# Start-up reordering across Pool, Scalar and Vector: finer waits on the staged second weight, weight statistics and first-batch work moved, query-norm step issued earlier

A Trainium2 kernel in raw Bass, reviewed for correctness before it was run.

## The reference

~~~python
import numpy as np
import jax
import jax.numpy as jnp
def _softmax(x, axis=-1):
    return jax.nn.softmax(x, axis=axis)
def _gelu(x):
    return jax.nn.gelu(x, approximate=True)
def _silu(x):
    return jax.nn.silu(x)
def _sigmoid(x):
    return jax.nn.sigmoid(x)
def _layernorm(x, axis=-1, eps=1e-05):
    m = jnp.mean(x, axis=axis, keepdims=True)
    v = jnp.var(x, axis=axis, keepdims=True)
    return (x - m) / jnp.sqrt(v + eps)
def _scatter_add(tgt, idx, src, axis=0):
    return tgt.at[idx].add(src)
def _segment_sum(src, seg, n):
    return jax.ops.segment_sum(src, seg, n)
kernel_name = 'mk_xattn_ffn_d1_seqx_r4_453614'
def setup_inputs(seed: int=0):
    np.random.seed(seed)
    _w = jnp.asarray
    def _rec_inputs():
        import jax
        import jax.numpy as jnp
        _rk = jax.random.key(seed)
        x = -0.000125 + 0.9999 * jax.random.normal(jax.random.fold_in(_rk, 1), (8, 512, 512), jnp.float32)
        _lenS = 512 - jax.random.randint(jax.random.fold_in(_rk, 7), (8,), 0, max(1, 512 // 4) + 1, jnp.int32)
        _lenS2 = 64 - jax.random.randint(jax.random.fold_in(_rk, 8), (8,), 0, max(1, 64 // 4) + 1, jnp.int32)
        _ctx_2048P = jax.random.normal(jax.random.fold_in(_rk, 11), (8, 16, 512), jnp.float32)
        _ctx_2048c = jax.random.dirichlet(jax.random.fold_in(_rk, 511), 0.3 * jnp.ones((16,), jnp.float32), (8, 64))
        _ctx_2048t = jnp.einsum('bsk,bkd->bsd', _ctx_2048c, _ctx_2048P)
        _ctx_2048t = _ctx_2048t * jax.lax.rsqrt(jnp.mean(jnp.square(_ctx_2048t)) + 1e-12) * 0.953939
        ctx_2048 = -0.000514642 + 1.00011 * (_ctx_2048t + 0.3 * jax.random.normal(jax.random.fold_in(_rk, 611), (8, 64, 512), jnp.float32))
        _validS = jnp.arange(512)[None, :] < _lenS[:, None]
        _validS2 = jnp.arange(64)[None, :] < _lenS2[:, None]
        _causal = jnp.tril(jnp.ones((512, 512), dtype=bool))
        mask_BxS2_bk0 = jnp.logical_not(jnp.broadcast_to(_validS2[:, :], (8, 64)))
        return (x, ctx_2048, mask_BxS2_bk0)
    x, ctx_2048, mask_BxS2_bk0 = _rec_inputs()
    def _L0_xattn_setup():
        import jax, jax.numpy as jnp
        import numpy as np
        key = jax.random.key(seed)
        k1, k2, k3 = jax.random.split(key, 3)
        B, S, D, M = (8, 512, 512, 128)
        hidden_states = jax.random.normal(k1, (B, S, D), dtype=jnp.float32)
        memory_tokens = jax.random.normal(k2, (B, M, D), dtype=jnp.float32)
        memory_mask = jax.random.randint(k3, (B, M), 0, 2).astype(jnp.bool_)
        return {'hidden_states': hidden_states, 'memory_tokens': memory_tokens, 'memory_mask': memory_mask}
    _L0_xattn_all = _L0_xattn_setup()
    _L0_xattn_in = {k: v for k, v in _L0_xattn_all.items() if k in ()}
    del _L0_xattn_all
    def _L0_ffn_setup():
        import jax, jax.numpy as jnp
        import numpy as np
        EPS = 1e-08
        def _rmsnorm(x, g):
            return g * (x * jax.lax.rsqrt(jnp.mean(x * x, axis=-1, keepdims=True) + EPS))
        def _act_quant(x):
            scale = 127.0 / jnp.clip(jnp.max(jnp.abs(x), axis=-1, keepdims=True), 0.0001, None)
            y = jnp.clip(jnp.round(x * scale), -128, 127) / scale
            return x + jax.lax.stop_gradient(y - x)
        def _ternary_quant(w):
            s = jnp.mean(jnp.abs(w))
            wq = jnp.round(jnp.tanh(w / (s + EPS))) * jnp.arctanh(s)
            return w + jax.lax.stop_gradient(wq - w)
        def _linear_bit(x, w, g):
            xq = _act_quant(_rmsnorm(x, g))
            wq = _ternary_quant(w)
            return jnp.einsum('bsd,od->bso', xq, wq)
        key = jax.random.key(seed)
        k = jax.random.split(key, 4)
        B, S, D, H = (4, 512, 512, 2048)
        std_up = float(np.sqrt(2.0 / (D + H)))
        std_dn = float(np.sqrt(2.0 / (H + D)))
        return {'x': jax.random.normal(k[0], (B, S, D), dtype=jnp.float32), 'w1': jax.random.normal(k[1], (H, D), dtype=jnp.float32) * std_up, 'g1': jnp.ones((D,), dtype=jnp.float32), 'w2': jax.random.normal(k[2], (H, D), dtype=jnp.float32) * std_up, 'g2': jnp.ones((D,), dtype=jnp.float32), 'w3': jax.random.normal(k[3], (D, H), dtype=jnp.float32) * std_dn, 'g3': jnp.ones((H,), dtype=jnp.float32)}
    _L0_ffn_all = _L0_ffn_setup()
    _L0_ffn_in = {k: v for k, v in _L0_ffn_all.items() if k in ('w1', 'g1', 'w2', 'g2', 'w3', 'g3')}
    del _L0_ffn_all
    return {'x': x, 'ctx_2048': ctx_2048, 'mask_BxS2_bk0': mask_BxS2_bk0, 'L0_ffn_w1': _L0_ffn_in['w1'], 'L0_ffn_g1': _L0_ffn_in['g1'], 'L0_ffn_w2': _L0_ffn_in['w2'], 'L0_ffn_g2': _L0_ffn_in['g2'], 'L0_ffn_w3': _L0_ffn_in['w3'], 'L0_ffn_g3': _L0_ffn_in['g3']}
def reference(x, ctx_2048, mask_BxS2_bk0, L0_ffn_w1, L0_ffn_g1, L0_ffn_w2, L0_ffn_g2, L0_ffn_w3, L0_ffn_g3):
    import jax
    import jax.numpy as jnp
    def _L0_xattn_ref(hidden_states, memory_tokens, memory_mask):
        import jax, jax.numpy as jnp
        import numpy as np
        B, S, D = hidden_states.shape
        scale = 1.0 / jnp.sqrt(jnp.asarray(D, hidden_states.dtype))
        scores = jnp.einsum('bsd,bmd->bsm', hidden_states, memory_tokens) * scale
        neg_inf = jnp.asarray(-1e+30, scores.dtype)
        scores = jnp.where(memory_mask[:, None, :], scores, neg_inf)
        attn = jax.nn.softmax(scores, axis=-1)
        readout = jnp.einsum('bsm,bmd->bsd', attn, memory_tokens)
        valid_b = jnp.any(memory_mask, axis=-1)
        out = jnp.where(valid_b[:, None, None], readout, jnp.zeros_like(readout))
        return out
    def _L0_ffn_ref(x, w1, g1, w2, g2, w3, g3):
        import jax, jax.numpy as jnp
        import numpy as np
        EPS = 1e-08
        def _rmsnorm(x, g):
            return g * (x * jax.lax.rsqrt(jnp.mean(x * x, axis=-1, keepdims=True) + EPS))
        def _act_quant(x):
            scale = 127.0 / jnp.clip(jnp.max(jnp.abs(x), axis=-1, keepdims=True), 0.0001, None)
            y = jnp.clip(jnp.round(x * scale), -128, 127) / scale
            return x + jax.lax.stop_gradient(y - x)
        def _ternary_quant(w):
            s = jnp.mean(jnp.abs(w))
            wq = jnp.round(jnp.tanh(w / (s + EPS))) * jnp.arctanh(s)
            return w + jax.lax.stop_gradient(wq - w)
        def _linear_bit(x, w, g):
            xq = _act_quant(_rmsnorm(x, g))
            wq = _ternary_quant(w)
            return jnp.einsum('bsd,od->bso', xq, wq)
        swish = jax.nn.silu(_linear_bit(x, w1, g1))
        x_v = _linear_bit(x, w2, g2)
        h = swish * x_v
        return _linear_bit(h, w3, g3)
    x = x + _L0_xattn_ref(_layernorm(x, axis=-1), ctx_2048, mask_BxS2_bk0)
    x = x + _L0_ffn_ref(_layernorm(x, axis=-1), L0_ffn_w1, L0_ffn_g1, L0_ffn_w2, L0_ffn_g2, L0_ffn_w3, L0_ffn_g3)
    return x
_drawn_inputs = setup_inputs
def setup_inputs(seed=0):
    import zlib
    import numpy as np
    out = dict(_drawn_inputs(seed))
    spreads = {'L0_ffn_g1': (1.0, 0.2), 'L0_ffn_g2': (1.0, 0.2), 'L0_ffn_g3': (1.0, 0.2)}
    factors = {}
    for name, (base, spread) in spreads.items():
        noise = np.random.default_rng([zlib.crc32(name.encode()), seed]).standard_normal(out[name].shape)
        drawn = base * np.exp(spread * noise) if base else spread * noise
        out[name] = jnp.asarray(drawn.astype(out[name].dtype))
    for name, factor in factors.items():
        out[name] = (out[name] * factor).astype(out[name].dtype)
    return out
~~~

## The kernel before

This version passed the check below.

Parts that the change does not touch are left out, as marked.

~~~python
from contextlib import ExitStack
import concourse.bass as bass
from concourse import mybir
ALU = mybir.AluOpType
ACT = mybir.ActivationFunctionType
AX_X = mybir.AxisListType.X
F32 = mybir.dt.float32
BF16 = mybir.dt.bfloat16
I16 = mybir.dt.int16
U8 = mybir.dt.uint8
P = 128
NEG = 1e30
LN_EPS = 1e-5
RMS_EPS = 1e-8
ACT_MAX_FLOOR = 1e-4
QMAX = 127.0
MAGIC = 1.5 * 2.0 ** 23
CODE = 0x4000
def bit_ffn_xattn(nc, x, xT, ctx_rows, mask, maskT, w1T, w2T, w3T, g1, g2, g3, out):
    B, S, D = x.shape
    M = ctx_rows.shape[1]
    H = g3.shape[0]
    KD = D // P
    KH = H // P
    TPB = S // P
    NT = B * TPB
    NCH = 4
    CH = H // NCH
    HB = 8
    HALF = HB * P
    NHALF = H // HALF
    WC = 4
    WN = D * H // P // WC
    SPLIT = B // 2
    assert CH == 512 and KD * 2 == HB and TPB == 4 and 2 * M == P and D == 512
    with ExitStack() as ctx:
        def sb(name, shape, dt=F32):
            return ctx.enter_context(nc.sbuf_tensor(name, shape, dt))
        def ps(name, shape, dt=F32):
            return ctx.enter_context(nc.psum_tensor(name, shape, dt))
        def sem(name):
            return ctx.enter_context(nc.semaphore(name))
        X = sb("X", [P, NT * D])
        stageA = X[:, SPLIT * TPB * D:]
        stageB = sb("stageB", [P, KD * H])
        W1q = sb("W1q", [P, NCH, KD, CH], BF16)
        W2q = sb("W2q", [P, NCH, KD, CH], BF16)
        W3q = sb("W3q", [P, KH, D], BF16)
        xTs = sb("xTs", [P, KD, TPB, P])
# ... lines 50 to 80 left out
        identb = sb("identb", [P, P], BF16)
        wabs = sb("wabs", [P, 3, WC])
        wsum = sb("wsum", [P, 3])
        ws = sb("ws", [P, 3])
# ... lines 85 to 104 left out
        NZ = 4
# ... lines 106 to 109 left out
        sg = [sb(f"sg{i}", [P, CH]) for i in range(2)]
        hp, gh, v3 = (stageB[:, i * H:(i + 1) * H] for i in range(3))
        q3T = stageB[:, 3 * H:3 * H + H // 2].bitcast(BF16).rearrange("p (k q) -> p k q", q=P)
        hss = sb("hss", [P, NHALF])
        hm = sb("hm", [P, NCH])
        hs1 = sb("hs1", [P, 1])
        hm1 = sb("hm1", [P, 1])
# ... lines 117 to 125 left out
        T = ps("T", [P, HB, P], BF16)
        DN = ps("DN", [P, D])
        R = [ps(f"R{i}", [P, D]) for i in range(2)]
# ... lines 129 to 145 left out
        s_w2_abs = sem("w2_abs")
        s_w3_abs = sem("w3_abs")
        s_w_tot = sem("w_tot")
        s_w_totred = sem("w_totred")
# ... lines 150 to 152 left out
        s_w1_tanh = sem("w1_tanh")
        s_w2_tanh = sem("w2_tanh")
        s_w3_tanh = sem("w3_tanh")
        s_w1_q = sem("w1_q")
        s_w2_q = sem("w2_q")
        s_w3_q = sem("w3_q")
        s_coef_step = sem("coef_step")
# ... lines 160 to 196 left out
        s_q12_made = sem("q12_made")
        s_up1_ps = sem("up1_ps")
        s_up2_ps = sem("up2_ps")
        s_silu_made = sem("silu_made")
# ... lines 201 to 218 left out
        s_stored = sem("stored")
        w_in = [[sem(f"w{i + 1}_in_{k}") for k in range(WC)] for i in range(3)]
        def xtile(t):
            return X[:, bass.ds(t * D, D)]
# ... lines 223 to 228 left out
        def batches(eng, slot):
            def four(b, **kw):
                for j in range(TPB):
                    slot(b, j, **kw)
            four(0, first=True, attn=True, prep=True)
            with eng.Fori(1, B - 2) as b:
                four(b, attn=True, prep=True)
            four(B - 2, attn=True)
            four(B - 1, last=True)
        def later(t, n=1):
            return not (isinstance(t, int) and t < n)
        @block.sync
        def _(sp):
# ... lines 242 to 269 left out
            load_x(0)
            for k in range(WC):
                load_w(stageA, w1T, k, w_in[0][k])
            load_ctxr(0)
            for i, g in enumerate((g1, g2)):
                sp.dma_start(g12b[:, i, :], g.partition_broadcast(P)).then_inc(s_gains_in, 16)
            for k in range(WC):
                load_w(stageB[:, :], w2T, k, w_in[1][k])
            load_ctxc(1)
            load_xT(1)
            load_x(1)
            sp.dma_start(g3b[:, :], g3.partition_broadcast(P)).then_inc(s_gain3_in, 16)
            load_ctxr(1)
            for k in range(WC):
                sp.wait_ge(s_w1_q, k + 1)
                load_w(stageA, w3T, k, w_in[2][k])
                if k < SPLIT - 2:
                    load_x(k + 2)
            sp.wait_ge(s_w3_q, WC)
            for a in range(SPLIT, B):
                load_x(a)
            def slot(b, j, first=False, last=False, attn=False, prep=False):
                if not (first and j < 2):
                    if j < 2:
                        store(b - 1, j + TPB - 2, b * TPB + j - 2)
# ... lines 295 to 307 left out
        def _(pool):
# ... lines 309 to 315 left out
            pool.wait_ge(s_const_mhalf, 1)
            def attention(a):
                pool.wait_ge(s_x_mv, a + 1)
                pool.nop(nofuse=True)
                nc.gpsimd.tensor_scalar(xve[:, :], xmv[:, :, 1], 1.0, LN_EPS, ALU.mult, ALU.add).then_inc(s_x_ve, 1)
                pool.wait_ge(s_x_ve, a + 1)
                if later(a):
                    pool.wait_ge(s_prob_made, TPB * a)
                nc.gpsimd.tensor_tensor(xrs[:, :], xve[:, :], mhalf[:, :], ALU.pow).then_inc(s_x_rs, 1)
                pool.wait_ge(s_x_rs, a + 1)
                pool.nop(nofuse=True)
                nc.gpsimd.tensor_scalar(rs[:, :], xrs[:, :], float(D) ** -0.5, 0.0, ALU.mult, ALU.add).then_inc(s_rs_made, 1)
            def stage_a_mean(t, j):
                pool.wait_ge(s_x1_made, t + 1)
                if later(t):
                    pool.wait_ge(s_a_ga, 2 * t)
                pool.nop(nofuse=True)
                nc.gpsimd.tensor_scalar(anm[:, :], x1sum[:, j:j + 1], -1.0 / D, 0.0, ALU.mult, ALU.add).then_inc(s_a_nm, 1)
            def stage_a_root(t):
                pool.wait_ge(s_a_vs, t + 1)
                pool.nop(nofuse=True)
                nc.gpsimd.tensor_scalar(avk[:, :], avs[:, :], (1.0 + RMS_EPS) / D, RMS_EPS * LN_EPS,
                                        ALU.mult, ALU.add).then_inc(s_a_vk, 1)
                pool.wait_ge(s_a_vk, t + 1)
                if later(t):
                    pool.wait_ge(s_a_f, t)
                nc.gpsimd.tensor_tensor(ak[:, :], avk[:, :], mhalf[:, 0:1], ALU.pow).then_inc(s_a_k, 1)
            def stage_a_worth(t, z):
                pool.wait_ge(s_a_max, t + 1)
                if later(t, NZ):
                    pool.wait_ge(s_silu_made, NCH * (t - NZ + 1))
                nc.gpsimd.tensor_tensor(asc[z][:, :], aa[z % 2][:, :], wc[:, 0:2], ALU.mult).then_inc(s_a_sc, 1)
                pool.wait_ge(s_a_sc, t + 1)
                pool.nop(nofuse=True)
                nc.gpsimd.tensor_scalar(asq[z][:, :], asc[z][:, 1:2], asc[z][:, 1:2], 1.0 / H, ALU.mult, ALU.mult)\
                    .then_inc(s_a_sq, 1)
            def round_12(t):
                pool.wait_ge(s_a_f, t + 1)
                if later(t):
                    pool.wait_ge(s_t12_ps, t)
                pool.nop(nofuse=True)
                for i in range(2):
                    nc.gpsimd.tensor_scalar(v12[:, i, :], ga[:, i, :], af[:, i:i + 1], MAGIC + CODE,
                                            ALU.mult, ALU.add).then_inc(s_v12_made, 1)
            def gain_3(t, n):
                pool.wait_ge(s_hp_made, NCH * t + n + 1)
                if later(t):
                    pool.wait_ge(s_v3_made, NHALF * (t - 1) + n * NHALF // NCH + 1)
                part = slice(n * CH, (n + 1) * CH)
                nc.gpsimd.tensor_tensor(gh[:, part], hp[:, part], g3b[:, part], ALU.mult).then_inc(s_gh_made, 1)
            def stage_h_root(t, z):
                pool.wait_ge(s_sq_made, NHALF * (t + 1))
                nc.gpsimd.tensor_tensor(hs1[:, :], hss[:, 0:1], hss[:, 1:2], ALU.add).then_inc(s_h_sum, 1)
                pool.wait_ge(s_h_sum, t + 1)
                pool.nop(nofuse=True)
                nc.gpsimd.tensor_scalar(hve[:, :], hs1[:, :], asq[z][:, :], RMS_EPS, ALU.mult, ALU.add).then_inc(s_h_ve, 1)
                pool.wait_ge(s_h_ve, t + 1)
                nc.gpsimd.tensor_tensor(hk[:, :], hve[:, :], mhalf[:, 0:1], ALU.pow).then_inc(s_h_k, 1)
            def round_3(t):
                pool.wait_ge(s_h_f, t + 1)
                for h in range(NHALF):
                    if later(t):
                        pool.wait_ge(s_t3_ps, NHALF * (t - 1) + h + 1)
                    pool.nop(nofuse=True)
                    nc.gpsimd.tensor_scalar(v3[:, h * HALF:(h + 1) * HALF], gh[:, h * HALF:(h + 1) * HALF],
                                            hf[:, :], MAGIC + CODE, ALU.mult, ALU.add).then_inc(s_v3_made, 1)
            steps = [0]
            def step(ins):
                steps[0] += 1
                ins.then_inc(s_coef_step, 1)
                pool.wait_ge(s_coef_step, steps[0])
            def arctanh_series(i):
                cols = slice(i, i + 1)
                sv, r, sq = ws[:, cols], ser[:, cols], sqr[:, cols]
                pool.wait_ge(s_w_mean, i + 1)
                nc.gpsimd.tensor_scalar(arg[:, 0, cols], sv, 1.0, 1.0, ALU.mult, ALU.add).then_inc(s_coef_arg, 1)
                nc.gpsimd.tensor_scalar(arg[:, 1, cols], sv, -1.0, 1.0, ALU.mult, ALU.add).then_inc(s_coef_arg, 1)
                step(nc.gpsimd.tensor_tensor(sq, sv, sv, ALU.mult))
                step(nc.gpsimd.tensor_scalar(r, sq, 1.0 / 17, 1.0 / 15, ALU.mult, ALU.add))
                for k in range(13, 0, -2):
                    step(nc.gpsimd.tensor_scalar(r, r, sq, 1.0 / k, ALU.mult, ALU.add))
                step(nc.gpsimd.tensor_scalar(low[:, cols], sv, 0.25, 1.0, ALU.is_lt, ALU.mult))
                step(nc.gpsimd.tensor_scalar(r, r, sv, low[:, cols], ALU.mult, ALU.mult))
                step(nc.gpsimd.tensor_scalar(high[:, cols], low[:, cols], -0.5, 0.5, ALU.mult, ALU.add))
            def arctanh_choice(c0, c1, n):
                cols = slice(c0, c1)
                r = ser[:, cols]
                pool.wait_ge(s_coef_ln, n)
                step(nc.gpsimd.tensor_tensor(lns[:, 0, cols], lns[:, 0, cols], lns[:, 1, cols], ALU.subtract))
                step(nc.gpsimd.tensor_tensor(high[:, cols], high[:, cols], lns[:, 0, cols], ALU.mult))
                step(nc.gpsimd.tensor_tensor(r, r, high[:, cols], ALU.add))
                nc.gpsimd.tensor_scalar(wc[:, cols], r, 1.0 / QMAX, 0.0, ALU.mult, ALU.add).then_inc(s_coef_ready, 1)
                pool.wait_ge(s_coef_ready, n)
            attention(0)
            arctanh_series(0)
            stage_a_mean(0, 0)
            stage_a_root(0)
            stage_a_mean(1, 1)
            round_12(0)
            arctanh_series(1)
            arctanh_choice(0, 2, 1)
            stage_a_worth(0, 0)
            stage_a_root(1)
            pool.wait_ge(s_gain3_in, 16)
            def slot(b, j, first=False, last=False, attn=False, prep=False):
                t = b * TPB + j
                ahead = not (last and j >= TPB - 2)
                if first and j == 0:
                    pool.wait_ge(s_w2_q, WC)
                gain_3(t, 0)
                gain_3(t, 1)
                if not (last and j == TPB - 1):
                    round_12(t + 1)
                    stage_a_worth(t + 1, (j + 1) % NZ)
                if ahead:
                    stage_a_mean(t + 2, (j + 2) % TPB)
                if first and j == 1:
                    arctanh_series(2)
                gain_3(t, 2)
                gain_3(t, 3)
                stage_h_root(t, j % NZ)
                if ahead:
                    stage_a_root(t + 2)
                if attn and j == 0:
                    attention(b + 1)
                round_3(t)
                if first and j == 1:
                    arctanh_choice(2, 3, 2)
            batches(pool, slot)
        @block.scalar
        def _(act):
            def attention_ccT(a):
                act.wait_ge(s_ccT_ps, a + 1)
                if later(a):
                    act.wait_ge(s_scores_ps, a)
                nc.scalar.copy(ccT[:, :, :].rearrange("p k m -> p (k m)"), R[0][:, 0:KD * M]).then_inc(s_ccT_made, 1)
            def attention_exp(a):
                act.wait_ge(s_rs_made, a + 1)
                act.wait_ge(s_sd_made, a + 1)
                if later(a):
                    act.wait_ge(s_probT_ps, a)
                for j in range(TPB):
                    nc.scalar.activation(prob[:, j, :], sd[:, j, :], ACT.Exp, scale=rs[:, j:j + 1],
                                         accum_out=psum_p[:, j:j + 1]).then_inc(s_prob_made, 1)
            def attention_probT(a):
                act.wait_ge(s_probT_ps, a + 1)
                nc.scalar.copy(probT[:, :, :].rearrange("p i q -> p (i q)"), R[0][:, 0:TPB // 2 * P])\
                    .then_inc(s_probT_made, 1)
            def stage_a_var(t):
                act.wait_ge(s_a_nm, t + 1)
                if later(t):
                    act.wait_ge(s_a_vk, t)
                nc.scalar.activation(junk_a[:, :], xtile(t), ACT.Square, bias=anm[:, :], accum_out=avs[:, :])\
                    .then_inc(s_a_vs, 1)
            def evac_12(t, q):
                act.wait_ge(s_t12_ps, t + 1)
                nc.scalar.activation(q12T[q][:, :, :].rearrange("p k q -> p (k q)"), Tint.rearrange("p k q -> p (k q)"),
                                     ACT.Copy, bias=-float(CODE)).then_inc(s_q12_made, 1)
            def evac_3(t, h):
                act.wait_ge(s_t3_ps, NHALF * t + h + 1)
                if later(t):
                    act.wait_ge(s_down_ps, t)
                nc.scalar.activation(q3T[:, h * HB:(h + 1) * HB, :].rearrange("p k q -> p (k q)"),
                                     Tint.rearrange("p k q -> p (k q)"), ACT.Copy, bias=-float(CODE)).then_inc(s_q3_made, 1)
            def silu(t, n, z):
                act.wait_ge(s_up1_ps, NCH * t + n + 1)
                if n == 0:
                    act.wait_ge(s_a_sc, t + 1)
                if later(t) or n >= 2:
                    act.wait_ge(s_hp_made, NCH * t + n - 1)
                nc.scalar.activation(sg[n % 2][:, :], S1[n % 2][:, :], ACT.Silu, scale=asc[z][:, 0:1])\
                    .then_inc(s_silu_made, 1)
            def square(t, h):
                act.wait_ge(s_hp_made, NCH * t + (h + 1) * NCH // NHALF)
                if later(t):
                    act.wait_ge(s_h_sum, t)
                nc.scalar.activation(junk[:, h * HALF:(h + 1) * HALF], hp[:, h * HALF:(h + 1) * HALF], ACT.Square,
                                     accum_out=hss[:, h:h + 1]).then_inc(s_sq_made, 1)
            def weight_abs(i, src, k, done):
                act.wait_ge(w_in[i][k], 16)
                unused = (W1f, W2f, W3f)[i]
                nc.scalar.activation(unused[:, k * WN:(k + 1) * WN], src[:, k * WN:(k + 1) * WN], ACT.Abs,
                                     accum_out=wabs[:, i, k:k + 1]).then_inc(done, 1)
            def weight_tanh(i, src, k, done):
                act.wait_ge(s_w_inv, i + 1)
                chunk = src[:, k * WN:(k + 1) * WN]
                nc.scalar.activation(chunk, chunk, ACT.Tanh, scale=winv[:, i:i + 1]).then_inc(done, 1)
            def logs(c0, c1, n):
                act.wait_ge(s_coef_arg, 2 * c1)
                nc.scalar.activation(lns[:, :, c0:c1], arg[:, :, c0:c1], ACT.Ln).then_inc(s_coef_ln, 1)
            attention_ccT(0)
            weight_abs(0, stageA, 0, s_w1_abs)
            weight_abs(0, stageA, 1, s_w1_abs)
            attention_exp(0)
            weight_abs(0, stageA, 2, s_w1_abs)
            attention_probT(0)
            weight_tanh(0, stageA, 0, s_w1_tanh)
            weight_tanh(0, stageA, 1, s_w1_tanh)
            stage_a_var(0)
            weight_tanh(0, stageA, 2, s_w1_tanh)
            weight_tanh(0, stageA, 3, s_w1_tanh)
            for k in range(2, WC):
                weight_abs(1, stageB[:, :], k, s_w2_abs)
            weight_tanh(1, stageB[:, :], 0, s_w2_tanh)
            logs(0, 2, 1)
            evac_12(0, 0)
            stage_a_var(1)
            weight_tanh(1, stageB[:, :], 1, s_w2_tanh)
            def slot(b, j, first=False, last=False, attn=False, prep=False):
                t = b * TPB + j
                old = not (first and j == 0)
                for n in range(NCH):
                    silu(t, n, j % NZ)
                    if n < 2 and first and j == 0:
                        weight_tanh(1, stageB[:, :], n + 2, s_w2_tanh)
                    if n == 1 and first and j == 0:
                        for k in range(2):
                            weight_abs(2, stageA, k, s_w3_abs)
                    if n == 0 and attn and j == 0:
                        attention_ccT(b + 1)
                    if n == 1 and attn and j == 1:
                        attention_probT(b + 1)
                    if n >= 1 and first and j == 1:
                        weight_tanh(2, stageA, n - 1, s_w3_tanh)
                    if n in (1, 2) and old:
                        if n == 2:
                            square(t, 0)
                        evac_3(t - 1, n - 1)
                if not old:
                    square(t, 0)
                if not (last and j == TPB - 1):
                    evac_12(t + 1, (j + 1) % 2)
                square(t, 1)
                if first and j == 1:
                    weight_tanh(2, stageA, WC - 1, s_w3_tanh)
                if not (last and j >= TPB - 2):
                    stage_a_var(t + 2)
                if attn and j == 0:
                    attention_exp(b + 1)
                if first and j == 0:
                    weight_abs(2, stageA, 2, s_w3_abs)
                if first and j == 1:
                    logs(2, 3, 2)
            batches(act, slot)
            for h in range(NHALF):
                evac_3(NT - 1, h)
        @block.vector
        def _(dve):
            def attention_cc(a):
                dve.wait_ge(s_ctxc_in, 16 * (a + 1))
                nc.vector.bn_stats(cstat[:, :], ctxc[:, :]).then_inc(s_cc_stat, 1)
                dve.wait_ge(s_cc_stat, a + 1)
                dve.nop(nofuse=True)
                nc.vector.bn_aggr(cmean[:, :], cstat[:, :]).then_inc(s_cc_mean, 1)
                dve.wait_ge(s_cc_mean, a + 1)
                if later(a):
                    dve.wait_ge(s_ccT_ps, a)
                nc.vector.tensor_scalar(cc[:, :], ctxc[:, :], cmean[:, 0:1], mcol[:, bass.ds(a, 1)],
                                        ALU.subtract, ALU.mult).then_inc(s_cc_made, 1)
            def attention_xstat(a, tiles):
                if tiles[0] == 0:
                    dve.wait_ge(s_x_in, 16 * (a + 1))
                    if later(a):
                        dve.wait_ge(s_x_mv, a)
                for j in tiles:
                    nc.vector.bn_stats(xstat[:, j, :], xtile(a * TPB + j)).then_inc(s_x_stat, 1)
                if tiles[-1] == TPB - 1:
                    dve.wait_ge(s_x_stat, TPB * (a + 1))
                    if later(a):
                        dve.wait_ge(s_x_ve, a)
                    dve.nop(nofuse=True)
                    for j in range(TPB):
                        ins = nc.vector.bn_aggr(xmv[:, j, :], xstat[:, j, :])
                    ins.then_inc(s_x_mv, 1)
            def attention_softmax(a):
                dve.wait_ge(s_scores_ps, a + 1)
                bias = mbias[:, bass.ds(a, 1), :].broadcast_to([P, TPB, M])
                nc.vector.tensor_tensor(sm[:, :, :], R[1][:, 0:TPB * M].rearrange("p (j m) -> p j m", j=TPB), bias,
                                        ALU.add).then_inc(s_scores_made, 1)
                dve.wait_ge(s_scores_made, a + 1)
                nc.vector.tensor_reduce(smax[:, :], sm[:, :, :], AX_X, ALU.max).then_inc(s_smax_made, 1)
                dve.wait_ge(s_smax_made, a + 1)
                if later(a):
                    dve.wait_ge(s_prob_made, TPB * a)
                nc.vector.tensor_tensor(sd[:, :, :], sm[:, :, :],
                                        smax[:, :].rearrange("p (j o) -> p j o", o=1).broadcast_to([P, TPB, M]),
                                        ALU.subtract).then_inc(s_sd_made, 1)
            def attention_norm(a):
                dve.wait_ge(s_prob_made, TPB * (a + 1))
                nc.vector.reciprocal(rinv[:, :], psum_p[:, :]).then_inc(s_rinv_made, 1)
                dve.wait_ge(s_rinv_made, a + 1)
                nc.vector.tensor_scalar(rval[:, :], rinv[:, :], valid[:, bass.ds(a, 1)], None, ALU.mult)\
                    .then_inc(s_rval_made, 1)
            def attention_x1(a, i):
                if i == 0:
# ... lines 611 to 638 left out
            def gate(t, n):
                dve.wait_ge(s_silu_made, NCH * t + n + 1)
                dve.wait_ge(s_up2_ps, NCH * t + n + 1)
                if later(t):
                    dve.wait_ge(s_sq_made, NHALF * (t - 1) + n * NHALF // NCH + 1)
                nc.vector.tensor_tensor(hp[:, n * CH:(n + 1) * CH], sg[n % 2][:, :], S2[n % 2][:, :], ALU.mult)\
                    .then_inc(s_hp_made, 1)
            def max_3(t, n):
                dve.wait_ge(s_gh_made, NCH * t + n + 1)
                nc.vector.tensor_reduce(hm[:, n:n + 1], gh[:, n * CH:(n + 1) * CH], AX_X, ALU.max,
                                        apply_absolute_value=True).then_inc(s_gh_max, 1)
            def stage_h_factor(t, z, q):
                dve.wait_ge(s_h_k, t + 1)
                nc.vector.tensor_tensor(hkk[:, :], hk[:, :], asc[z][:, 1:2], ALU.mult).then_inc(s_h_kk, 1)
                dve.wait_ge(s_gh_max, NCH * (t + 1))
                nc.vector.tensor_reduce(hm1[:, :], hm[:, :], AX_X, ALU.max).then_inc(s_h_max, 1)
                dve.wait_ge(s_h_kk, t + 1)
# ... lines 656 to 663 left out
            def result(t):
# ... lines 665 to 667 left out
                nc.vector.scalar_tensor_tensor(out=xt, in0=DN[:, :], scalar=hsc[:, :], in1=xt, op0=ALU.mult,
                                               op1=ALU.add).then_inc(s_x2_made, 1)
            def weight_abs(i, src, k, done):
                dve.wait_ge(w_in[i][k], 16)
                nc.vector.tensor_reduce(wabs[:, i, k:k + 1], src[:, k * WN:(k + 1) * WN], AX_X, ALU.add,
                                        apply_absolute_value=True).then_inc(done, 1)
            def weight_mean(i):
                n = i + 1
                dve.wait_ge(s_w_tot, n)
                nc.vector.tensor_reduce(wsum[:, i:n], DN[:, 0:WC], AX_X, ALU.add).then_inc(s_w_totred, 1)
                dve.wait_ge(s_w_totred, n)
                nc.vector.tensor_scalar(ws[:, i:n], wsum[:, i:n], 1.0 / (D * H), None, ALU.mult).then_inc(s_w_mean, 1)
# ... lines 680 to 694 left out
            dve.wait_ge(s_mask_f, 1)
            nc.vector.tensor_reduce(valid[:, :], maskf[:, :, :], AX_X, ALU.max).then_inc(s_valid_ready, 1)
            dve.wait_ge(s_valid_ready, 1)
            attention_xstat(0, range(TPB))
            attention_softmax(0)
            attention_norm(0)
            weight_abs(0, stageA, 3, s_w1_abs)
            weight_mean(0)
            weight_abs(1, stageB[:, :], 0, s_w2_abs)
            attention_x1(0, 0)
            weight_round(stageA, W1f, 0, s_w1_tanh, s_w1_q)
            weight_abs(1, stageB[:, :], 1, s_w2_abs)
            dve.wait_ge(s_gains_in, 32)
            stage_a_gain(0)
            stage_a_max(0)
            stage_a_factor(0, 0)
            weight_round(stageA, W1f, 1, s_w1_tanh, s_w1_q)
            weight_mean(1)
            attention_x1(0, 1)
            attention_cc(1)
            weight_round(stageB[:, :], W2f, 0, s_w2_tanh, s_w2_q)
            weight_round(stageA, W1f, 2, s_w1_tanh, s_w1_q)
            weight_round(stageA, W1f, 3, s_w1_tanh, s_w1_q)
            stage_a_gain(1)
            weight_round(stageB[:, :], W2f, 1, s_w2_tanh, s_w2_q)
            def slot(b, j, first=False, last=False, attn=False, prep=False):
                t = b * TPB + j
                ahead = not (last and j >= TPB - 2)
                if not (first and j < 2):
                    result(t - 2)
                gate(t, 0)
                if first and j == 1:
                    weight_mean(2)
                if first and j == 0:
                    weight_round(stageB[:, :], W2f, 2, s_w2_tanh, s_w2_q)
                    stage_a_max(1)
                    stage_a_factor(1, 1)
                gate(t, 1)
                if first and j == 0:
                    weight_round(stageB[:, :], W2f, 3, s_w2_tanh, s_w2_q)
                if attn and j == 1:
                    attention_norm(b + 1)
                max_3(t, 0)
                if prep and j == 2:
                    attention_xstat(b + 2, (1,))
                if prep and j == 3:
                    attention_cc(b + 2)
                gate(t, 2)
                if first and j == 1:
                    weight_round(stageA, W3f, 0, s_w3_tanh, s_w3_q)
                max_3(t, 1)
                if attn and j == 0:
                    attention_softmax(b + 1)
                if prep and j == 0:
                    if first:
                        attention_xstat(1, range(TPB))
                    attention_xstat(b + 2, (0,))
                gate(t, 3)
                if first and j == 1:
                    weight_round(stageA, W3f, 1, s_w3_tanh, s_w3_q)
                max_3(t, 2)
                if ahead:
                    stage_a_gain(t + 2)
                if first and j == 1:
                    weight_round(stageA, W3f, 2, s_w3_tanh, s_w3_q)
                max_3(t, 3)
                if ahead:
                    stage_a_max(t + 2)
                if first and j == 1:
                    weight_round(stageA, W3f, 3, s_w3_tanh, s_w3_q)
                stage_h_factor(t, j % NZ, j % 2)
                if ahead:
                    stage_a_factor(t + 2, j % 2)
                if first and j == 0:
                    weight_abs(2, stageA, 3, s_w3_abs)
                if first and j == 1:
                    dve.wait_ge(s_coef_ready, 2)
                if not (first and j == 0):
                    worth_3(t - 1, (j + 1) % 2)
                if attn and j in (1, 2):
                    attention_x1(b + 1, j - 1)
                if prep and j == 3:
                    attention_xstat(b + 2, (2, 3))
            batches(dve, slot)
            result(NT - 2)
            dve.wait_ge(s_x2_made, NT - 1)
            worth_3(NT - 1, (NT - 1) % 2)
            result(NT - 1)
        @block.tensor
        def _(pe):
            pe.wait_ge(s_ident_f, 1)
            pe.wait_ge(s_ident_b, 1)
            pe.wait_ge(s_const_ones, 1)
            def attention_ccT(a):
                pe.wait_ge(s_cc_made, a + 1)
                if later(a):
                    pe.wait_ge(s_x1_made, TPB * a)
                pe.nop(nofuse=True)
                for k in range(KD):
                    mm = nc.tensor.transpose(R[0][:, k * M:(k + 1) * M], cc[:, k * P:(k + 1) * P], identf[0:M, 0:M])
                mm.then_inc(s_ccT_ps, 1)
            def attention_scores(a):
                pe.wait_ge(s_ccT_made, a + 1)
                pe.wait_ge(s_xT_in, 16 * (a + 1))
                for j in range(TPB):
                    for k in range(KD):
                        mm = nc.tensor.matmul(R[1][:, j * M:(j + 1) * M], xTs[:, k, j, :], ccT[:, k, :],
                                              start=(k == 0), stop=(k == KD - 1))
                mm.then_inc(s_scores_ps, 1)
            def attention_probT(a):
                pe.wait_ge(s_prob_made, TPB * (a + 1))
                for i in range(TPB // 2):
                    mm = nc.tensor.transpose(R[0][:, i * P:(i + 1) * P],
                                             prob[:, 2 * i:2 * i + 2, :].rearrange("p j m -> p (j m)"), identf[:, :])
                mm.then_inc(s_probT_ps, 1)
            def attention_readout(a, i):
                if i == 0:
                    pe.wait_ge(s_probT_made, a + 1)
                    pe.wait_ge(s_ctxr_in, 32 * (a + 1))
                else:
                    pe.wait_ge(s_x1_made, TPB * a + 2)
                for e in range(2):
                    mm = nc.tensor.matmul(R[e][:, :], probT[e * M:(e + 1) * M, i, :], ctxr[e * M:(e + 1) * M, :],
                                          start=True, stop=True)
                mm.then_inc(s_ro_ps, 1)
            def weight_total(i, done):
                pe.wait_ge(done, WC)
                if i > 0:
                    pe.wait_ge(s_w_totred, i)
                nc.tensor.matmul(DN[:, 0:WC], ones[:, :], wabs[:, i, :], start=True, stop=True).then_inc(s_w_tot, 1)
            def transpose_12(t):
                pe.wait_ge(s_v12_made, 2 * (t + 1))
# ... lines 827 to 845 left out
            def up(t, n, q):
                if n == 0:
                    pe.wait_ge(s_q12_made, t + 1)
                for i, (bank, w, wq, done, used) in enumerate(((S1, W1q, s_w1_q, s_up1_ps, s_silu_made),
                                                               (S2, W2q, s_w2_q, s_up2_ps, s_hp_made))):
                    if later(t) or n >= 2:
                        pe.wait_ge(used, NCH * t + n - 1)
                    if not later(t):
                        pe.wait_ge(wq, n + 1)
                    for k in range(KD):
# ... lines 856 to 858 left out
            def down(t):
# ... lines 860 to 862 left out
                for k in range(KH):
                    if not later(t) and k % (KH // WC) == 0:
                        pe.wait_ge(s_w3_q, k // (KH // WC) + 1)
                    mm = nc.tensor.matmul(DN[:, :], q3T[:, k, :], W3q[:, k, :], start=(k == 0), stop=(k == KH - 1))
                mm.then_inc(s_down_ps, 1)
# ... lines 868 to 874 left out
            transpose_12(0)
            def slot(b, j, first=False, last=False, attn=False, prep=False):
                t = b * TPB + j
                old = not (first and j == 0)
                q = j % 2
                a = b + 1
                up(t, 0, q)
                if attn and j == 0:
                    attention_ccT(a)
                up(t, 1, q)
                if first and j == 1:
                    weight_total(2, s_w3_abs)
                if attn and j == 0:
                    attention_scores(a)
                if attn and j == 1:
                    attention_probT(a)
                if attn and j == 2:
                    attention_readout(a, 1)
                if old:
                    transpose_3(t - 1, 0)
                up(t, 2, q)
                if attn and j == 1:
                    attention_readout(a, 0)
                if old:
                    transpose_3(t - 1, 1)
                up(t, 3, q)
                if not (last and j == TPB - 1):
                    transpose_12(t + 1)
                if first and j == 1:
# ... lines 904 to 910 left out
def kernel(**inputs):
# ... lines 912 to 914 left out
    P_ = 128
# ... lines 916 to 919 left out
    def blocks(w, chunks):
        K, N = w.shape
# ... lines 922 to 937 left out
    args = [nc.dram_tensor(f"in_{n}", a.shape, mybir.dt.from_np(a.dtype), kind="ExternalInput").ap()
            for n, a in arrays.items()]
    out = nc.dram_tensor("out_x2", (Bn, Sn, Dn), F32, kind="ExternalOutput").ap()
# ... lines 941 to 944 left out
~~~

## The change

The change shortens the start-up of the fused attention and ternary-FFN kernel. Pool waits only for the chunks of the staged second weight whose space it is about to overwrite, instead of for all four. Scalar issues the first SiLU before the remaining tanh chunks and takes over the last absolute-sum of the third weight from Vector. Vector's statistics for batches 1 and 2 move to later places in the first two slots, and in steady state Pool computes the next batch's softmax scale earlier in the slot.

~~~diff
--- before.py
+++ after.py
@@ -371,8 +371,10 @@
                 nc.gpsimd.tensor_scalar(hve[:, :], hs1[:, :], asq[z][:, :], RMS_EPS, ALU.mult, ALU.add).then_inc(s_h_ve, 1)
                 pool.wait_ge(s_h_ve, t + 1)
                 nc.gpsimd.tensor_tensor(hk[:, :], hve[:, :], mhalf[:, 0:1], ALU.pow).then_inc(s_h_k, 1)
             def round_3(t):
+                if not later(t):
+                    pool.wait_ge(s_w2_q, 3)
                 pool.wait_ge(s_h_f, t + 1)
                 for h in range(NHALF):
                     if later(t):
                         pool.wait_ge(s_t3_ps, NHALF * (t - 1) + h + 1)
@@ -420,24 +422,26 @@
             def slot(b, j, first=False, last=False, attn=False, prep=False):
                 t = b * TPB + j
                 ahead = not (last and j >= TPB - 2)
                 if first and j == 0:
-                    pool.wait_ge(s_w2_q, WC)
+                    pool.wait_ge(s_w2_q, 2)
                 gain_3(t, 0)
                 gain_3(t, 1)
                 if not (last and j == TPB - 1):
                     round_12(t + 1)
                     stage_a_worth(t + 1, (j + 1) % NZ)
                 if ahead:
                     stage_a_mean(t + 2, (j + 2) % TPB)
+                if attn and j == 0 and not first:
+                    attention(b + 1)
                 if first and j == 1:
                     arctanh_series(2)
                 gain_3(t, 2)
                 gain_3(t, 3)
                 stage_h_root(t, j % NZ)
                 if ahead:
                     stage_a_root(t + 2)
-                if attn and j == 0:
+                if attn and j == 0 and first:
                     attention(b + 1)
                 round_3(t)
                 if first and j == 1:
                     arctanh_choice(2, 3, 2)
@@ -477,13 +481,13 @@
                     act.wait_ge(s_down_ps, t)
                 nc.scalar.activation(q3T[:, h * HB:(h + 1) * HB, :].rearrange("p k q -> p (k q)"),
                                      Tint.rearrange("p k q -> p (k q)"), ACT.Copy, bias=-float(CODE)).then_inc(s_q3_made, 1)
             def silu(t, n, z):
-                act.wait_ge(s_up1_ps, NCH * t + n + 1)
                 if n == 0:
                     act.wait_ge(s_a_sc, t + 1)
                 if later(t) or n >= 2:
                     act.wait_ge(s_hp_made, NCH * t + n - 1)
+                act.wait_ge(s_up1_ps, NCH * t + n + 1)
                 nc.scalar.activation(sg[n % 2][:, :], S1[n % 2][:, :], ACT.Silu, scale=asc[z][:, 0:1])\
                     .then_inc(s_silu_made, 1)
             def square(t, h):
                 act.wait_ge(s_hp_made, NCH * t + (h + 1) * NCH // NHALF)
@@ -518,18 +522,19 @@
                 weight_abs(1, stageB[:, :], k, s_w2_abs)
             weight_tanh(1, stageB[:, :], 0, s_w2_tanh)
             logs(0, 2, 1)
             evac_12(0, 0)
-            stage_a_var(1)
-            weight_tanh(1, stageB[:, :], 1, s_w2_tanh)
             def slot(b, j, first=False, last=False, attn=False, prep=False):
                 t = b * TPB + j
                 old = not (first and j == 0)
                 for n in range(NCH):
                     silu(t, n, j % NZ)
-                    if n < 2 and first and j == 0:
-                        weight_tanh(1, stageB[:, :], n + 2, s_w2_tanh)
+                    if n == 0 and first and j == 0:
+                        weight_tanh(1, stageB[:, :], 1, s_w2_tanh)
+                        stage_a_var(1)
+                        weight_tanh(1, stageB[:, :], 2, s_w2_tanh)
                     if n == 1 and first and j == 0:
+                        weight_tanh(1, stageB[:, :], 3, s_w2_tanh)
                         for k in range(2):
                             weight_abs(2, stageA, k, s_w3_abs)
                     if n == 0 and attn and j == 0:
                         attention_ccT(b + 1)
@@ -544,17 +549,19 @@
                 if not old:
                     square(t, 0)
                 if not (last and j == TPB - 1):
                     evac_12(t + 1, (j + 1) % 2)
+                if first and j == 0:
+                    weight_abs(2, stageA, 2, s_w3_abs)
                 square(t, 1)
                 if first and j == 1:
                     weight_tanh(2, stageA, WC - 1, s_w3_tanh)
                 if not (last and j >= TPB - 2):
                     stage_a_var(t + 2)
+                if first and j == 0:
+                    weight_abs(2, stageA, 3, s_w3_abs)
                 if attn and j == 0:
                     attention_exp(b + 1)
-                if first and j == 0:
-                    weight_abs(2, stageA, 2, s_w3_abs)
                 if first and j == 1:
                     logs(2, 3, 2)
             batches(act, slot)
             for h in range(NHALF):
@@ -745,13 +752,15 @@
                 max_3(t, 1)
                 if attn and j == 0:
                     attention_softmax(b + 1)
                 if prep and j == 0:
-                    if first:
-                        attention_xstat(1, range(TPB))
-                    attention_xstat(b + 2, (0,))
+                    if not first:
+                        attention_xstat(b + 2, (0,))
                 gate(t, 3)
-                if first and j == 1:
+                if first and j == 0:
+                    attention_xstat(1, range(TPB))
+                if first and j == 1:
+                    attention_xstat(2, (0,))
                     weight_round(stageA, W3f, 1, s_w3_tanh, s_w3_q)
                 max_3(t, 2)
                 if ahead:
                     stage_a_gain(t + 2)
@@ -764,10 +773,8 @@
                     weight_round(stageA, W3f, 3, s_w3_tanh, s_w3_q)
                 stage_h_factor(t, j % NZ, j % 2)
                 if ahead:
                     stage_a_factor(t + 2, j % 2)
-                if first and j == 0:
-                    weight_abs(2, stageA, 3, s_w3_abs)
                 if first and j == 1:
                     dve.wait_ge(s_coef_ready, 2)
                 if not (first and j == 0):
                     worth_3(t - 1, (j + 1) % 2)
~~~

## The check

The check is the build for the chip, then a run in the instruction-level simulator with its race detector on. The run must end, and the outputs must be finite and agree with the reference within bounds. The ways it can end:

A. it passes
B. a data race: two accesses to the same memory (SBUF, PSUM or DRAM) that nothing orders, a PSUM bank conflict among them
C. a semaphore race: a wait that different increments can meet, or an increment or clear that is not ordered with a wait and can change what the wait sees
D. deadlock or hang: instructions wait on each other for ever, whether the build finds the cycle, the simulator stops, or the run times out
E. NaN or inf turns up in an output or on the way
F. wrong values: finite, but they differ from the reference by more than the check allows
G. a read of memory that was never written or still holds another tile's data, or an access out of bounds
H. the build refuses the kernel: no space, an operand or instruction that the hardware rules do not allow, or a check of the builder such as low-precision accumulation
I. the chip stops the program with an error

## The review, before the run

**Aliases in stageB (riskiest).** `WN` = 512·2048/128/4 = 2048 = H. So w2 chunk 0 lies under `hp`, chunk 1 under `gh`, chunk 2 under `v3`, and chunk 3 under `q3T`. The old wait for all four chunks is now split.
- `hp`: Vector's `gate(0, 0)` waits for `s_up2_ps`, which PE raises only after its wait for `s_w2_q` ≥ 1, as before.
- `gh`: Pool writes it in `gain_3(0, n)` after `pool.wait_ge(s_w2_q, 2)`. All 2048 columns lie in chunk 1. Safe.
- `v3`: `round_3(0)` waits `s_w2_q` ≥ 3, and `s_h_f` also follows that rounding. Safe.
- `q3T`: Scalar's `evac_3(0, h)` has no direct wait on chunk 3, and Pool no longer supplies one. PE does. `up(0, 3)` runs `pe.wait_ge(wq, n + 1)` with value 4 on `s_w2_q`. `transpose_3(0, 0)` comes a slot later on PE, and `evac_3` waits `s_t3_ps`. Ordered.

This split deserves the least trust, because the last link runs through another engine.

**Deadlock at start.** `weight_tanh(1, ..., 1)` and `stage_a_var(1)` now follow `silu(0, 0)`.
- That SiLU needs `s_a_sc` ≥ 1. Pool issues `stage_a_worth(0, 0)` before `stage_a_root(1)`, which is the step that waits for the moved variance.
- It also needs `s_up1_ps` ≥ 1. That takes only W1 chunk 0 and `evac_12(0, 0)`, both earlier.
- Vector blocks in `weight_round(..., 1)` until tanh 1, but nothing before that tanh needs later Vector work.
- Vector's `weight_round(..., 2)` and `stage_a_factor(1, 1)` need tanh 2 and variance 1. Both precede `attention_ccT(1)` on Scalar.
- Tanh 3 still follows `silu(0, 1)`, which needs only W1 chunk 1 and work PE can already do. No cycle.

**anm and avs.** `stage_a_mean(2)` overwrites `anm` after Pool has passed `stage_a_root(1)`, which waits `s_a_vs` ≥ 2. The late `stage_a_var(1)` has therefore finished reading. `avs` is guarded by `s_a_vk`.

**Third weight.** `s_w3_abs` still gets four increments, now all from Scalar, and PE waits for `WC`.
- Chunk 3 arrives after `s_w1_q` ≥ 4, which Vector reaches before its first slot.
- The extra output into `W3f` chunk 3 is overwritten by `weight_round` only after `s_w3_tanh` ≥ 4, the same pattern as chunks 0 to 2.
- Scalar's `weight_abs(2, ..., 3)` comes before any slot-1 tanh, so `weight_total(2, ...)` in slot 1 can complete.
- The Abs sum accumulates in fp32, as for the other chunks.

**Vector statistics.** `attention_xstat(1, ...)` still runs once, after `gate(0, 3)`. `s_x_mv` reaches 2 before Pool's `attention(1)`, which in the first slot stays after `stage_a_root(2)`. Scalar's `attention_exp(1)` comes after the squares and `stage_a_var(2)` that Pool needs first, so there is no cycle. Batch 2 tile 0 moves to slot 1. Tiles 1 and 2–3 stay in slots 2 and 3, so `s_x_stat` still reaches 12. The waits `s_x_mv` ≥ 2 and `s_x_in` ≥ 48 protect `xstat` and `X`.

**Pool `attention(b + 1)` moved up for later batches.** It needs `s_x_mv` ≥ b+2, finished at the end of Vector's slot (b−1, 3). Pool has already consumed `hp` from slot (b, 0) by then, so the wait is already met. `s_prob_made` ≥ 4(b+1) comes from the previous batch's exp and protects `rs`. The two conditions `first` and `not first` give one call per batch, so the counts are unchanged.

**silu waits.** The three waits are the same conjunction in another order. `S1`, `sg` and `asc` keep their guards.

**Numerics, shapes, space.** No buffer, dtype or bank changes. The remaining risk is in lines not shown, such as an alias of `junk` or a wait inside `stage_a_gain`. An alias of `junk` with chunk 3 would already have been unordered in the passing version.

A 0.87, B 0.05, C 0.01, D 0.04, E 0.005, F 0.015, G 0.005, H 0.003, I 0.002

Forecast: A

## The result

The version passed the check.

## Which parts matter

Each of these was run through the same check:

- the change without its part at lines 375 to 424 (from `pool.wait_ge(s_h_f, t + 1)`) of the kernel before: passed the check
- the change without its part at lines 432 to 439 (from `if first and j == 1:`) of the kernel before: passed the check
- the change without its part at lines 481 to 486 (from `act.wait_ge(s_up1_ps, NCH * t + n + 1)`) of the kernel before: passed the check

## Why

The full version passed with the race detector on. It also passed with each of three parts taken out singly:
- the split Pool wait on `s_w2_q`;
- the earlier `attention(b + 1)` on Pool;
- the reordered waits in `silu`.

None of those three is needed to pass this check given the rest. The new Scalar order, the third weight's last Abs sum and the Vector moves were never taken out alone, so for them the argument below rests on code.

**Staged second weight.** `WN` is 512 · 2048 / 128 / 4 = 2048, equal to `H`. Chunks 0 to 3 of `stageB` therefore lie under `hp`, `gh`, `v3` and `q3T`.
- Pool's first write to `gh` follows `pool.wait_ge(s_w2_q, 2)`, and all of `gh` is chunk 1.
- `round_3(0)` writes `v3` after `pool.wait_ge(s_w2_q, 3)`.
- Chunk 3 has no direct wait on Scalar. PE's `up(0, 3)` reaches `pe.wait_ge(wq, n + 1)` with the value 4 on `s_w2_q`. PE issues `transpose_3(0, 0)` only after that, and `evac_3(0, 0)` waits for `s_t3_ps`.

A copy into `q3T` that did not hang on `s_t3_ps` would have lost that link. Scalar's earlier wait on `s_hp_made` in `square(0, 1)` is met by a gate that Vector issues after chunk 3's rounding, so whether it would have lost all order was not run. How much the first two waits matter is open. Vector issues `weight_round` for chunk 1 before `gate(0, 0)`, and `gain_3(0, 0)` also waits for `s_hp_made`. `round_3(0)` likewise waits for `s_h_f`, raised after chunk 2's rounding. Lower values there were not run.

**Order on Scalar.** `silu(0, 0)` now stands before tanh 1 and `stage_a_var(1)`.
- Its `s_a_sc` comes from `stage_a_worth(0, 0)`, which Pool issues before `stage_a_root(1)`, the step that waits for that variance.
- Its `s_up1_ps` needs the first W1 chunk and `evac_12(0, 0)`, both earlier.
- `silu(0, 1)` needs PE to pass the second half of `up(0, 0)` and `attention_ccT(1)`. These need tanh 0, `attention_cc(1)` and `attention_x1(0, 1)`, all ahead of Vector's wait for tanh 1.

A small slip could hang. Suppose `stage_a_var(1)` stood after `silu(0, 3)`. That SiLU waits for `s_hp_made` ≥ 2, hence for `gate(0, 1)`. On Vector `stage_a_factor(1, 1)` stands before that gate. It needs the root for tile 1, which Pool cannot make until `s_a_vs` reaches 2. This was not run, and the body of `stage_a_factor` is left out.

**Shared scalars.** Pool overwrites `anm` for tile 2 after `stage_a_root(1)` has passed `pool.wait_ge(s_a_vs, t + 1)`, so the delayed variance has read it. `stage_a_var(2)` waits for `s_a_vk` ≥ 2 before writing `avs`.

**Third weight.** `s_w3_abs` still receives four increments: chunks 0, 1, 2 and 3, all from Scalar in the first slot. `weight_total(2, s_w3_abs)` waits for `WC` in the next slot. Had Vector's call been removed without a new one on Scalar, the count would have stopped at 3.

**Statistics.** `attention_xstat(1, ...)` runs once, after `gate(0, 3)`. Batch 2 gets tile 0 in slot 1, tile 1 in slot 2, and tiles 2 and 3 in slot 3, so `s_x_stat` reaches 12. With the unguarded `attention_xstat(b + 2, (0,))` kept as well, Vector would wait in the first slot for `s_x_mv` ≥ 2, which its own `attention_xstat(1, ...)` raises only after `gate(0, 3)`, and would not go on; this was not run.

**Pool attention.** `not first` and `first` are exclusive, so each batch gets one call. For `b` ≥ 1, `s_x_mv` ≥ b + 2 was raised at the end of Vector's slot (b − 1, 3).

The evidence does not show that the start-up became shorter.

## On a chip

The Trainium skill page "DMA: Bandwidth & Descriptors" states that when two transfers in flight share a semaphore, a wait for the first one's count can pass before its data has landed. The printed waits show `s_x_in` shared by the `x` loads of all batches, and `load_x` is left out; the check, which reports a wait that different increments can meet, passed. Any gain in time rests on nothing shown.

## The review in hindsight

The forecast was right. The deciding step was to map the four chunks of `stageB` onto `hp`, `gh`, `v3` and `q3T`, and then to find the order for chunk 3 on PE: "`up(0, 3)` runs `pe.wait_ge(wq, n + 1)` with value 4 on `s_w2_q`". Counting the `s_w3_abs` increments and placing `stage_a_worth(0, 0)` before `stage_a_root(1)` closed the other two main suspicions.

One step was too short. "Tanh 3 still follows `silu(0, 1)`, which needs only W1 chunk 1 and work PE can already do" does not say what that work is. PE runs the second half of `up(0, 0)` and `attention_ccT(1)` before `up(0, 1)`. Those need tanh 0 and Vector's `attention_cc(1)` and `attention_x1(0, 1)`, which do stand before Vector's wait for tanh 1. The conclusion holds, but this is where a hidden cycle could have been.

## What to carry to other kernels

When one wait for a whole staging buffer is split by chunk, map every chunk to the buffer laid over it and find a wait for each, including chunks whose order now runs through another engine. When work moves within one engine's queue, check that what now stands before it needs nothing that waits for it, and follow the in-order work of the other engines too. When a step moves to another engine or slot, recount the increments of its semaphore. A part whose removal still passes is not needed to pass that check given the rest, which does not show it to be useless for speed.
